# A change to a kernel

A Trainium2 kernel in raw Bass. Each change is traced through the code before it is run; then its result is given, and at the end why.

## The inputs

From the reference program:

~~~python
kernel_name = 'mk_seq_preln_d1_jaxref_r8_125019'
_drawn_inputs = setup_inputs
def setup_inputs(seed: int=0):
    np.random.seed(seed)
    _w = jnp.asarray
    def _L0_attn_setup():
        import jax, jax.numpy as jnp
        import numpy as np
        B, S, HID = (1, 256, 512)
        NH, NKV = (32, 8)
        HD = HID // NH
        GROUPS = NH // NKV
        ROPE_THETA = 10000.0
        def _rope_cos_sin(seq_len, head_dim, dtype=jnp.float32):
            inv_freq = 1.0 / ROPE_THETA ** (jnp.arange(0, head_dim, 2, dtype=jnp.float32) / head_dim)
            t = jnp.arange(seq_len, dtype=jnp.float32)
            freqs = jnp.outer(t, inv_freq)
            emb = jnp.concatenate([freqs, freqs], axis=-1)
            return (jnp.cos(emb).astype(dtype), jnp.sin(emb).astype(dtype))
        def _rotate_half(x):
            x1, x2 = jnp.split(x, 2, axis=-1)
            return jnp.concatenate([-x2, x1], axis=-1)
        def _apply_rope(x, cos, sin):
            return x * cos[None, None] + _rotate_half(x) * sin[None, None]
        key = jax.random.key(seed)
        k1, k2, k3, k4, k5 = jax.random.split(key, 5)
        return {'hidden_states': jax.random.normal(k1, (B, S, HID), jnp.float32), 'Wq': jax.random.normal(k2, (NH * HD, HID), jnp.float32) * 0.02, 'Wk': jax.random.normal(k3, (NKV * HD, HID), jnp.float32) * 0.02, 'Wv': jax.random.normal(k4, (NKV * HD, HID), jnp.float32) * 0.02, 'Wo': jax.random.normal(k5, (HID, NH * HD), jnp.float32) * 0.02}
    _L0_attn_in = _L0_attn_setup()
    def _L0_ffn_setup():
        import jax, jax.numpy as jnp
        import numpy as np
        HIDDEN = 512
        INTER = 1376
        key = jax.random.key(seed)
        k0, k1, k2, k3 = jax.random.split(key, 4)
        scale_h = 1.0 / np.sqrt(HIDDEN)
        scale_i = 1.0 / np.sqrt(INTER)
        return {'x': jax.random.normal(k0, (4, 32, HIDDEN), dtype=jnp.float32), 'w_gate': jax.random.normal(k1, (INTER, HIDDEN), dtype=jnp.float32) * scale_h, 'w_up': jax.random.normal(k2, (INTER, HIDDEN), dtype=jnp.float32) * scale_h, 'w_down': jax.random.normal(k3, (HIDDEN, INTER), dtype=jnp.float32) * scale_i}
    _L0_ffn_in = _L0_ffn_setup()
    _d = {'L0_attn_hidden_states': _L0_attn_in['hidden_states'], 'L0_attn_Wq': _L0_attn_in['Wq'], 'L0_attn_Wk': _L0_attn_in['Wk'], 'L0_attn_Wv': _L0_attn_in['Wv'], 'L0_attn_Wo': _L0_attn_in['Wo'], 'L0_ffn_w_gate': _L0_ffn_in['w_gate'], 'L0_ffn_w_up': _L0_ffn_in['w_up'], 'L0_ffn_w_down': _L0_ffn_in['w_down']}
    _x0 = _d['L0_attn_hidden_states']
    _d['L0_attn_hidden_states'] = jax.random.normal(jax.random.fold_in(jax.random.key(seed), 1), (2, 1024, 512), dtype=_x0.dtype)
    del _x0
    return _d
def setup_inputs(seed=0):
    import zlib
    import numpy as np
    out = dict(_drawn_inputs(seed))
    spreads = {}
    factors = {'L0_attn_Wq': 8.0, 'L0_attn_Wk': 8.0, 'L0_attn_Wv': 2.691, 'L0_attn_Wo': 2.788}
    for name, (base, spread) in spreads.items():
        noise = np.random.default_rng([zlib.crc32(name.encode()), seed]).standard_normal(out[name].shape)
        drawn = base * np.exp(spread * noise) if base else spread * noise
        out[name] = jnp.asarray(drawn.astype(out[name].dtype))
    for name, factor in factors.items():
        out[name] = (out[name] * factor).astype(out[name].dtype)
    return out
~~~

## The kernel

This version passes the check below. Parts that the changes do not touch are left out, as marked.

~~~python
from contextlib import ExitStack
import concourse.bass as bass
from concourse import mybir
ALU = mybir.AluOpType
ACT = mybir.ActivationFunctionType
F32 = mybir.dt.float32
F32R = mybir.dt.float32r
BF16 = mybir.dt.bfloat16
P = 128
HID = 512
KT = HID // P
BATCH, SEQ = 2, 1024
TOK = BATCH * SEQ
# ... lines 14 to 16 left out
HD = HID // NH
GH = NH // NKV
QROWS, KROWS = NH * HD, NKV * HD
QK = QROWS + KROWS
QKV = QK + KROWS
# ... lines 22 to 24 left out
STACK = 6 * HD
STACKM = STACK + PARTS
INTER = 1376
IT = -(-INTER // P)
# ... lines 29 to 31 left out
def wait(engine, sem, value):
    if not (isinstance(value, int) and value <= 0):
        engine.wait_ge(sem, value)
# ... lines 35 to 42 left out
    engine.affine_select(out=tensor[:, :], in_=tensor[:, :], compare_op=ALU.not_equal, fill=1.0, base=0,
                         pattern=[[-1, P]], channel_multiplier=1).then_inc(sem, 1)
# ... lines 45 to 56 left out
def phase_a(nc, x, wqkv_t, cos_t, sin_t, q_parts, k_parts, v_all):
    with ExitStack() as ctx:
        def sb(name, shape, dt):
            return ctx.enter_context(nc.sbuf_tensor(name, shape, dt))
        def ps(name, shape):
            return ctx.enter_context(nc.psum_tensor(name, shape, F32))
        def sem(name):
            return ctx.enter_context(nc.semaphore(name))
        w_raw = sb("a_w_raw", [P, KT, QKV], F32)
        w_hi = sb("a_w_hi", [P, KT, QKV], F32R)
        w_lo = sb("a_w_lo", [P, KT, QKV], F32R)
# ... lines 68 to 76 left out
        xn = sb("a_xn", [P, 2, HID], F32)
        xn_hi = sb("a_xn_hi", [P, 2, HID], F32R)
        xn_lo = sb("a_xn_lo", [P, 2, HID], F32R)
# ... lines 80 to 93 left out
        w_hi_ready = sem("a_w_hi_ready")
        w_lo_ready = sem("a_w_lo_ready")
# ... lines 96 to 101 left out
        xn_hi_done = sem("a_xn_hi_done")
        passed = sem("a_passed")
        xn_lo_done = sem("a_xn_lo_done")
# ... lines 105 to 114 left out
        block = ctx.enter_context(nc.Block())
        def tok(t):
            return bass.ds(t * P, P)
        def store(engine, b):
            for done in (part0_done, part1_done, part2_done):
                engine.wait_ge(done, ST * (b + 1))
            for m in range(PARTS):
                at = bass.ds(b * SEQ, SEQ)
                engine.dma_start(q_parts[m, b * QROWS:(b + 1) * QROWS, :].rearrange("(c p) t -> p c t", p=P),
                                 parts[:, m, 0:QROWS // P, at]).then_inc(parts_out, 16)
                engine.dma_start(k_parts[m, b * KROWS:(b + 1) * KROWS, :],
                                 parts[:, m, QROWS // P, at]).then_inc(parts_out, 16)
        @block.sync
        def _(sp):
            sp.dma_start(x_in[:, 0, :], x[0:P, :]).then_inc(x_loaded[0], 16)
            sp.dma_start(x_in[:, 1, :], x[P:2 * P, :]).then_inc(x_loaded[1], 16)
            sp.dma_start(w_raw[:, :, :], wqkv_t.rearrange("(k p) n -> p k n", p=P)).then_inc(weights_in, 16)
            for b in range(BATCH):
                sp.dma_start(cos[:, b * ST:(b + 1) * ST, :], cos_t.rearrange("(t p) d -> p t d", p=P)).then_inc(tables_in, 16)
                sp.dma_start(sin[:, b * ST:(b + 1) * ST, :], sin_t.rearrange("(t p) d -> p t d", p=P)).then_inc(tables_in, 16)
            def load(t, s):
                sp.wait_ge(xn_done, t - 1)
                sp.dma_start(x_in[:, s, :], x[tok(t), :]).then_inc(x_loaded[s], 16)
            with sp.Fori(1, TT // 2) as pair:
                load(2 * pair, 0)
                load(2 * pair + 1, 1)
            store(sp, 1)
            sp.wait_ge(parts_out, 16 * 2 * PARTS * BATCH)
        @block.gpsimd
        def _(pool):
            identity(pool, pool_const, ident, 0)
            pool.memset(eps[:, :], EPS).then_inc(pool_const, 1)
            pool.memset(v_all[:, :, :, :], 1.0).then_inc(ones_set, 1)
            def add(t, s):
                pool.wait_ge(cos_done, t + 1)
                pool.wait_ge(sin_done, 2 * t + 2)
                wait(pool, rt_done, t - 1)
                pool.tensor_tensor(roped[:, s, :], by_cos[:, s, :], by_sin[:, s, :], ALU.add).then_inc(roped_done, 1)
            def last_part(t, s):
                pool.wait_ge(part1_done, t + 1)
                pool.tensor_tensor(parts[:, 2, :, tok(t)], rest[:, s, :].rearrange("p (c t) -> p c t", c=QKT),
                                   parts[:, 1, :, tok(t)], ALU.subtract).then_inc(part2_done, 1)
            def step(t, s):
                if exists(t - 2):
                    last_part(t - 2, s)
                if exists(t):
                    add(t, s)
            over_tiles(pool, step)
        @block.scalar
        def _(act):
# ... lines 165 to 168 left out
            def hi(t, s):
                act.wait_ge(xt_done, t + 1)
                wait(act, qkv_done, t - 1)
                act.activation(xn_hi[:, s, :], xt_ps[:, s, :], ACT.Copy).then_inc(xn_hi_done, 1)
            def values(t, s):
                act.wait_ge(sin_done, 2 * t + 2)
                src = qkv_ps[:, s, QK:QKV].rearrange("p (g d) -> p g d", d=HD)
# ... lines 176 to 208 left out
        def _(dve):
# ... lines 210 to 226 left out
            def lo(t, s):
# ... lines 228 to 230 left out
            def rotate(t, s):
# ... lines 232 to 240 left out
                for a, b in ((0, half), (half, 0)):
                    dve.tensor_tensor(to[:, :, a:a + half], heads[:, :, b:b + half],
                                      sin[:, bass.ds(t, 1), a:a + half].to_broadcast([P, n, half]),
                                      ALU.mult).then_inc(sin_done, 1)
            def remainder(t, s):
# ... lines 246 to 248 left out
                dve.tensor_tensor(rest[:, s, :].rearrange("p (c t) -> p c t", c=QKT),
                                  rt_ps[:, 0:QK].rearrange("p (c t) -> p c t", c=QKT),
                                  parts[:, 0, :, tok(t)], ALU.subtract).then_inc(rest_done, 1)
            def step(t, s):
# ... lines 253 to 257 left out
                if isinstance(t, int) and t == -2:
                    for k in range(KT):
                        dve.wait_ge(w_hi_ready, k + 1)
                        dve.tensor_tensor(w_lo[:, k, :], w_raw[:, k, :], w_hi[:, k, :].bitcast(F32),
                                          ALU.subtract).then_inc(w_lo_ready, 1)
# ... lines 263 to 269 left out
        def _(pe):
            def x_transposes(t, s):
                pe.wait_ge(xn_done, t + 1)
                wait(pe, xn_lo_done, t - 1)
                for k in range(KT):
                    mm = pe.transpose(xt_ps[:, s, k * P:(k + 1) * P], xn[:, s, k * P:(k + 1) * P], ident[:, :])
                mm.then_inc(xt_done, 1)
            def products(t, s):
                pe.wait_ge(xn_hi_done, t + 1)
                pe.wait_ge(xn_lo_done, t + 1)
# ... lines 280 to 282 left out
                for c0, c1 in ((0, QROWS), (QROWS, QKV)):
                    n = 0
                    for k in range(KT):
                        for a, w in ((xn_hi, w_hi), (xn_hi, w_lo), (xn_lo, w_hi)):
                            mm = pe.matmul(qkv_ps[:, s, c0:c1], a[:, s, k * P:(k + 1) * P], w[:, k, c0:c1],
                                           start=(n == 0), stop=(n == 3 * KT - 1))
                            n += 1
                mm.then_inc(qkv_done, 1)
            def r_transposes(t, s):
                pe.wait_ge(roped_done, t + 1)
                wait(pe, rest_done, t)
                for c in range(QKT):
                    mm = pe.transpose(rt_ps[:, c * P:(c + 1) * P], roped[:, s, c * P:(c + 1) * P], ident[:, :])
                mm.then_inc(rt_done, 1)
            def step(t, s):
# ... lines 298 to 301 left out
                if exists(t):
                    if isinstance(t, int) and t == 0:
                        pe.wait_ge(w_lo_ready, KT)
# ... lines 305 to 307 left out
def phase_b(nc, q_parts, k_parts, v_all, o_rows):
# ... lines 309 to 317 left out
    ERING = 3
# ... lines 319 to 366 left out
    with ExitStack() as ctx:
        def sb(name, shape, dt):
            return ctx.enter_context(nc.sbuf_tensor(name, shape, dt))
        def ps(name, shape, dt=F32):
            return ctx.enter_context(nc.psum_tensor(name, shape, dt))
        def sem(name):
            return ctx.enter_context(nc.semaphore(name))
# ... lines 374 to 397 left out
        turned = sem("b_turned")
# ... lines 399 to 407 left out
        block = ctx.enter_context(nc.Block())
# ... lines 409 to 411 left out
        def _(sp):
            def load(g):
                done = stack_in[g.slot]
                rows = 0
                for m in range(PARTS):
                    copies = PARTS - m
                    for r in range(copies):
                        sp.dma_start(q_stack[g.slot][rows + r * HD:rows + (r + 1) * HD, :, :],
                                     q_parts[m, bass.ds(g.n * GH * HD, GH * HD), :].rearrange("(h d) t -> d h t", d=HD)
                                     ).then_inc(done, 16)
                        sp.dma_start(k_stack[g.slot][rows + r * HD:rows + (r + 1) * HD, :],
                                     k_parts[r, bass.ds(g.n * HD, HD), :]).then_inc(done, 16)
                    rows += copies * HD
                sp.dma_start(v_here[g.slot][:, :, :], v_all[:, bass.ds(g.n, 1), :, :].rearrange("p a j d -> p (a j) d")
                             ).then_inc(done, 16)
            def neg_rows(g):
                sp.wait_ge(turn_copied, g.n + 1)
                for m in range(PARTS):
                    sp.dma_start(q_stack[g.slot][STACK + m:STACK + m + 1, :, :].rearrange("m h (i t) -> m (h i) t", t=P),
                                 neg_max_t[m * UNITS:(m + 1) * UNITS, :]).then_inc(neg_in, 16)
            def store(g, hf):
                sp.wait_ge(o_copied, 2 * g.n + hf + 1)
                sp.dma_start(o_rows[bass.ds(g.n, 1), :, hf * HALF:(hf + 1) * HALF].rearrange("a p t -> (a p) t"),
                             o_sb[:, hf, :]).then_inc(o_stored[hf], 16)
            def step(g):
                if g.has(2):
                    wait(sp, pv_done, NC * g.n)
                    load(g.next(2))
                if not (isinstance(g.n, int) and g.n == 0):
                    store(g.next(-1), 1)
                store(g, 0)
                if g.has(1):
                    neg_rows(g.next(1))
            load(At(0, 0))
            load(At(0, 1))
            neg_rows(At(0, 0))
            over_groups(sp, step)
            store(At(0, NG - 1), 1)
            sp.wait_ge(o_stored[0], 16 * NG)
            sp.wait_ge(o_stored[1], 16 * NG)
        @block.gpsimd
        def _(pool):
# ... lines 454 to 465 left out
            def split(g):
                mx, rs, ng = maxima[:, g.slot, :], max_rest, neg_max
                base = SPLIT * g.n
                pool.wait_ge(max_read, UNITS * (g.n + 1))
                wait_apart(pool, turned, g.n, pool_passed)
                pool.tensor_scalar(ng[:, 0, :], mx, -1.0, None, ALU.mult).then_inc(neg_done, 1)
                wait_apart(pool, neg_done, base + 1, pool_passed)
                pool.tensor_tensor(rs[:, 0, :], mx, ng[:, 0, :], ALU.add).then_inc(neg_done, 1)
                wait_apart(pool, neg_done, base + 2, pool_passed)
                pool.tensor_scalar(ng[:, 1, :], rs[:, 0, :], -1.0, None, ALU.mult).then_inc(neg_done, 1)
                wait_apart(pool, neg_done, base + 3, pool_passed)
                pool.tensor_tensor(rs[:, 1, :], rs[:, 0, :], ng[:, 1, :], ALU.add).then_inc(neg_done, 1)
                wait_apart(pool, neg_done, base + 4, pool_passed)
                pool.tensor_scalar(ng[:, 2, :], rs[:, 1, :], -1.0, None, ALU.mult).then_inc(neg_done, 1)
# ... lines 480 to 484 left out
        @block.scalar
        def _(act):
            def copy_turn(g):
                act.wait_ge(turned, g.n + 1)
                wait(act, neg_in, 16 * PARTS * g.n)
                act.activation(neg_max_t[:, :], turn_ps, ACT.Copy).then_inc(turn_copied, 1)
            def copy_o(g, hf):
                act.wait_ge(pv_done, NC * g.n + (NC if hf else ST // 2))
                wait(act, o_stored[hf], 16 * g.n)
                act.activation(o_sb[:, hf, :], o_ps[:, :], ACT.Copy).then_inc(o_copied, 1)
            def step(g):
                for c in range(NC):
# ... lines 497 to 506 left out
                    if c == 1 and not (isinstance(g.n, int) and g.n == 0):
# ... lines 508 to 513 left out
        @block.vector
        def _(dve):
            dve.wait_ge(mask_set, 2)
            def unit(g, u):
                i, h = unit_of(u)
                w = P * (i + 1)
                b0 = HALF * banks_of(u)[0]
                dve.wait_ge(scores_max, UNITS * g.n + u + 1)
                wait_apart(dve, max_read, UNITS * g.n + u - 3, dve_passed)
                dve.tensor_tensor_reduce(masked[:, u % 4, 0:w], max_ps[:, b0:b0 + w], mask[:, SEQ - w:], 1.0, NEG,
                                         ALU.add, ALU.max, maxima[:, g.slot, h * ST + i:h * ST + i + 1]).then_inc(max_read, 1)
            for u in range(UNITS):
                unit(At(0, 0), u)
            for u in range(AHEAD):
                unit(At(0, 1), u)
            def step(g):
                for here in PLAN:
                    for kind, by, u in here:
                        if kind == "u" and g.has(by):
                            unit(g.next(by), u)
            over_groups(dve, step)
        @block.tensor
        def _(pe):
            def stacked(g):
                pe.wait_ge(stack_in[g.slot], 16 * LOADS * (g.turn + 1))
            def max_scores(g, u):
# ... lines 540 to 547 left out
                for k0 in range(0, w, HALF):
                    n = min(HALF, w - k0)
                    mm = pe.matmul(max_ps[:, b0 + k0:b0 + k0 + n], q_stack[g.slot][0:STACK, h, i * P:(i + 1) * P],
                                   k_stack[g.slot][0:STACK, k0:k0 + n], start=True, stop=True)
                mm.then_inc(scores_max, 1)
            def turn(g, after):
                pe.wait_ge(neg_done, SPLIT * (g.n + 1))
                if after is not None:
                    pe.wait_ge(max_read, UNITS * after.n + TURN - 1)
                pe.transpose(turn_ps, neg_max[:, :, :].rearrange("p m u -> p (m u)"), ident[:, :]).then_inc(turned, 1)
            def exp_scores(g, c, h):
# ... lines 559 to 564 left out
                mm = pe.matmul(exp_ps[:, i % ERING, 0:w], k_stack[g.slot][0:STACKM, j * P:(j + 1) * P],
                               q_stack[g.slot][0:STACKM, h, q0:q0 + w], start=True, stop=c not in DIAG)
                if c in DIAG:
                    mm = pe.matmul(exp_ps[:, i % ERING, 0:P], ident[:, :], future[:, :], start=False, stop=True)
                mm.then_inc(scores_exp, 1)
            def times_values(g, c):
# ... lines 571 to 576 left out
                for h in range(GH):
                    mm = pe.matmul(o_ps[h * 2 * HD:(h + 1) * 2 * HD, o0:o0 + w], v_here[g.slot][:, j, :],
                                   probs[:, c % PRING, h, 0:w], start=(j == 0), stop=(j == (hf + 1) * ST // 2 - 1),
                                   skip_group_check=True)
                mm.then_inc(pv_done, 1)
            def step(g):
                for c in range(NC):
# ... lines 584 to 592 left out
                    elif not (isinstance(g.n, int) and g.n == 0):
# ... lines 594 to 598 left out
                max_scores(At(0, 0), u)
            for u in range(TURN):
                max_scores(At(0, 1), u)
            turn(At(0, 0), At(0, 1))
            for u in range(TURN, AHEAD):
                max_scores(At(0, 1), u)
# ... lines 605 to 617 stand in the diff
            return ctx.enter_context(nc.sbuf_tensor(name, shape, dt))
        def ps(name, shape):
            return ctx.enter_context(nc.psum_tensor(name, shape, F32))
        def sem(name):
            return ctx.enter_context(nc.semaphore(name))
        w_raw = sb("c_w_raw", [P, KT, HID], F32)
# ... lines 624 to 629 stand in the diff
        rsum = sb("c_rsum", [P, 2, NH], F32)
        attn = sb("c_attn", [P, 2, HID], F32)
        attn_hi = sb("c_attn_hi", [P, 2, HID], F32R)
        attn_lo = sb("c_attn_lo", [P, 2, HID], F32R)
        x1_sb = sb("c_x1_sb", [P, 2, HID], F32)
        stats = sb("c_stats", [P, 2, 6], F32)
# ... lines 636 to 638 left out
        xn = sb("c_xn", [P, 2, HID], F32)
        xt_sb = sb("c_xt_sb", [P, 2, HID], F32)
        ot_ps = ps("c_ot_ps", [P, 2, 1024])
        at_ps = ps("c_at_ps", [P, HID])
        y_ps = ps("c_y_ps", [P, HID])
        xt_ps = ps("c_xt_ps", [P, HID])
# ... lines 645 to 650 left out
        w_hi_ready = sem("c_w_hi_ready")
        w_lo_ready = sem("c_w_lo_ready")
# ... lines 653 to 659 left out
        x1_done = sem("c_x1_done")
        stats_done = sem("c_stats_done")
        var_done = sem("c_var_done")
        std_done = sem("c_std_done")
        rstd_done = sem("c_rstd_done")
        xn_done = sem("c_xn_done")
# ... lines 666 to 672 stand in the diff
        def twice(s, t):
            return 16 * (t // 2 + 1) if isinstance(t, int) else 8 * (t - s) + 16
        @block.sync
        def _(sp):
            def load_o(t, s):
                wait(sp, ot_done, t - 1)
                if isinstance(t, int):
                    b, i = t // ST, t % ST
                    sp.dma_start(o_in[:, s, :, :], o_rows[b * NKV:(b + 1) * NKV, :, i * P:(i + 1) * P].rearrange("g p t -> p g t")
                                 ).then_inc(o_loaded[s], 16)
                else:
                    sp.dma_start(o_in[:, s, :, :], o_rows[bass.ds(t // ST * NKV, NKV), :, bass.ds(t % ST * P, P)].rearrange("g p t -> p g t")
                                 ).then_inc(o_loaded[s], 16)
            def load_x(t, s):
                wait(sp, x1_done, t - XRING + 1)
                sp.dma_start(x_in[:, bass.ds(t % XRING, 1), :].rearrange("p a n -> p (a n)"), x[tok(t), :]).then_inc(x_loaded[s], 16)
            def step(t, s):
                if exists(t + 2):
                    load_o(t + 2, s)
                    load_x(t + 2, s)
                if isinstance(t, int) and t == -1:
                    sp.dma_start(w_raw[:, :, :], wo_t.rearrange("(k p) n -> p k n", p=P)).then_inc(w_in, 16)
            over_tiles(sp, step)
            for s in range(2):
                sp.wait_ge(x1_stored[s], 8 * TT)
                sp.wait_ge(xt_stored[s], 8 * TT)
        @block.gpsimd
# ... lines 700 to 705 stand in the diff
            def hi(t, s):
                act.wait_ge(at_done, t + 1)
                wait(act, y_done, t - 1)
                act.activation(attn_hi[:, s, :], at_ps[:, :], ACT.Copy).then_inc(attn_hi_done, 1)
            def std_of(t, s):
                act.wait_ge(var_done, t + 1)
                wait(act, rstd_done, t - 1)
                act.activation(std[:, s, :], mean_var[:, s, 1:2], ACT.Sqrt, bias=eps[:, :]).then_inc(std_done, 1)
            def out(t, s):
                act.wait_ge(xt_done, t + 1)
                if isinstance(t, int):
# ... lines 717 to 719 left out
                act.activation(xt_sb[:, s, :], xt_ps[:, :], ACT.Copy).then_inc(xt_copied, 1)
            def store_x1(t, s):
                act.wait_ge(x1_done, t + 1)
                act.dma_start(x1[tok(t), :], x1_sb[:, s, :]).then_inc(x1_stored[s], 16)
            def store_xt(t, s):
                act.wait_ge(xt_copied, t + 1)
                act.dma_start(xn_t[:, tok(t)].rearrange("(k p) t -> p k t", p=P),
                              xt_sb[:, s, :].rearrange("p (k t) -> p k t", k=KT)).then_inc(xt_stored[s], 16)
            def step(t, s):
                if exists(t + 1):
                    hi(t + 1, 1 - s)
# ... lines 731 to 737 stand in the diff
                    std_of(t, s)
                    store_x1(t, s)
                if exists(t - 1):
                    store_xt(t - 1, 1 - s)
            over_tiles(act, step)
        @block.vector
        def _(dve):
            def divide(t, s):
# ... lines 746 to 748 left out
                rows = ot_ps[:, s, :].rearrange("p (h r) -> p h r", r=2 * HD)
                dve.reciprocal(rsum[:, s, :].unsqueeze(2), rows[:, :, HD:HD + 1]).then_inc(rsum_done, 1)
                dve.wait_ge(rsum_done, t + 1)
                dve.tensor_tensor(attn[:, s, :].rearrange("p (h d) -> p h d", d=HD), rows[:, :, 0:HD],
                                  rsum[:, s, :].unsqueeze(2).to_broadcast([P, NH, HD]), ALU.mult).then_inc(attn_done, 1)
            def lo(t, s):
                dve.wait_ge(attn_hi_done, t + 1)
                dve.tensor_tensor(attn_lo[:, s, :], at_ps[:, :], attn_hi[:, s, :].bitcast(F32),
                                  ALU.subtract).then_inc(attn_lo_done, 1)
            def residual(t, s):
                dve.wait_ge(y_done, t + 1)
                dve.wait_ge(x_loaded[s], twice(s, t))
                if isinstance(t, int):
# ... lines 762 to 765 left out
                dve.tensor_tensor(x1_sb[:, s, :], y_ps[:, :], x_in[:, bass.ds(t % XRING, 1), :].rearrange("p a n -> p (a n)"), ALU.add).then_inc(x1_done, 1)
# ... lines 767 to 771 left out
            def normalise(t, s):
# ... lines 773 to 776 left out
                dve.tensor_scalar(xn[:, s, :], x1_sb[:, s, :], mean_var[:, s, 0:1], rstd[:, s, :],
                                  ALU.subtract, ALU.mult).then_inc(xn_done, 1)
            def step(t, s):
                if exists(t + 2):
                    divide(t + 2, s)
                if exists(t + 1):
# ... lines 783 to 789 stand in the diff
            over_tiles(dve, step)
        @block.tensor
        def _(pe):
            def o_transposes(t, s):
                pe.wait_ge(o_loaded[s], twice(s, t))
                wait(pe, attn_done, t - 1)
                for g in range(NKV):
                    mm = pe.transpose(ot_ps[:, s, g * P:(g + 1) * P], o_in[:, s, g, :], ident[:, :])
                mm.then_inc(ot_done, 1)
            def a_transposes(t, s):
                pe.wait_ge(attn_done, t + 1)
                wait(pe, attn_lo_done, t)
                for k in range(KT):
                    mm = pe.transpose(at_ps[:, k * P:(k + 1) * P], attn[:, s, k * P:(k + 1) * P], ident[:, :])
                mm.then_inc(at_done, 1)
            def products(t, s):
# ... lines 806 to 808 left out
                for k in range(KT):
                    for a, w in ((attn_hi, w_hi), (attn_hi, w_lo), (attn_lo, w_hi)):
                        mm = pe.matmul(y_ps[:, :], a[:, s, k * P:(k + 1) * P], w[:, k, :],
                                       start=(n == 0), stop=(n == 3 * KT - 1))
                        n += 1
                mm.then_inc(y_done, 1)
            def x_transposes(t, s):
                pe.wait_ge(xn_done, t + 1)
                wait(pe, xt_copied, t)
                for k in range(KT):
                    mm = pe.transpose(xt_ps[:, k * P:(k + 1) * P], xn[:, s, k * P:(k + 1) * P], ident[:, :])
                mm.then_inc(xt_done, 1)
            def step(t, s):
# ... lines 822 to 824 left out
                    a_transposes(t + 1, 1 - s)
                if exists(t):
                    if isinstance(t, int) and t == 0:
                        pe.wait_ge(w_lo_ready, KT)
                    products(t, s)
                if exists(t - 1):
# ... lines 831 to 840 stand in the diff
        def sb(name, shape, dt):
            return ctx.enter_context(nc.sbuf_tensor(name, shape, dt))
        def ps(name, shape):
# ... lines 844 to 868 stand in the diff
        xn_lo_done = sem("d_xn_lo_done")
        g_done = sem("d_g_done")
        u_done = sem("d_u_done")
        gate_done = sem("d_gate_done")
        prod_done = sem("d_prod_done")
        h_hi_done = sem("d_h_hi_done")
# ... lines 875 to 1012 stand in the diff
                r = rows(i)
# ... lines 1014 to 1051 stand in the diff
    x1 = nc.dram_tensor("x1", [TOK, HID], F32, kind="Internal").ap()
    xn_t = nc.dram_tensor("xn_t", [HID, TOK], F32, kind="Internal").ap()
# ... lines 1054 to 1061 stand in the diff
    import concourse.bacc as bacc
    from concourse.bass_utils import run_bass_kernel_spmd
    inv_freq = (1.0 / np.float32(10000.0) ** (np.arange(0, HD, 2, dtype=np.float32) / np.float32(HD))).astype(np.float32)
    angle = np.outer(np.arange(SEQ, dtype=np.float32), inv_freq).astype(np.float32)
    cos_t = np.concatenate([np.cos(angle), np.cos(angle)], axis=1).astype(np.float32)
    sin_t = np.concatenate([-np.sin(angle), np.sin(angle)], axis=1).astype(np.float32)
    def turned(w):
        return np.ascontiguousarray(np.asarray(w).T)
    arrays = {
# ... lines 1071 to 1078 stand in the diff
    }
    nc = bacc.Bacc("TRN2", target_bir_lowering=False, num_devices=1)
    args = [nc.dram_tensor(f"in_{name}", a.shape, mybir.dt.from_np(a.dtype), kind="ExternalInput").ap()
            for name, a in arrays.items()]
    out = nc.dram_tensor("out_0", (TOK, HID), F32, kind="ExternalOutput").ap()
    transformer_layer(nc, *args, out)
    r = run_bass_kernel_spmd(nc, [{f"in_{name}": a for name, a in arrays.items()}], core_ids=[0])
    return r.results[0]["out_0"].reshape(BATCH, SEQ, HID)
~~~

## The check

Each version is built for the chip and then run in the instruction-level simulator with its race detector on. The run must end, and the outputs must be finite and agree with the reference within bounds. A version can fail by a data race, a semaphore race, a deadlock, NaN or inf, wrong values, a read of memory that it has not written, or a refusal by the build. The simulator fills memory that was never written with NaN and refuses most reads of bytes that still belong to an earlier tile.

## Change 1, to the kernel above

~~~diff
--- before.py
+++ after.py
@@ -605,13 +605,19 @@
             over_groups(pe, step)
             times_values(At(0, NG - 1), NC - 2)
             times_values(At(0, NG - 1), NC - 1)
-def split_weights(act, dve, k, raw, hi, lo, hi_ready, lo_ready):
-    if act is not None:
-        act.activation(hi, raw, ACT.Copy).then_inc(hi_ready, 1)
-    if dve is not None:
-        dve.wait_ge(hi_ready, k + 1)
-        dve.tensor_tensor(lo, raw, hi.bitcast(F32), ALU.subtract).then_inc(lo_ready, 1)
-def phase_c(nc, x, wo_t, o_rows, x1, xn_t):
+def split_weights(pool, pieces, loaded, hi_ready, lo_ready):
+    def load(k):
+        wait(pool, lo_ready, k - 1)
+        pool.dma_start(pieces[k][1], pieces[k][0]).then_inc(loaded[k % 2], 16)
+    load(0)
+    for k, (_, raw, hi, lo) in enumerate(pieces):
+        if k + 1 < len(pieces):
+            load(k + 1)
+        pool.wait_ge(loaded[k % 2], 16 * (k // 2 + 1))
+        pool.tensor_copy(hi, raw).then_inc(hi_ready, 1)
+        pool.wait_ge(hi_ready, k + 1)
+        pool.tensor_tensor(lo, raw, hi.bitcast(F32), ALU.subtract).then_inc(lo_ready, 1)
+def phase_c(nc, x, wo_t, o_rows, x1, xn_t, wgu_t, w_up):
     XRING = 4
     with ExitStack() as ctx:
         def sb(name, shape, dt):
@@ -624,6 +630,7 @@
         w_hi = sb("c_w_hi", [P, KT, HID], F32R)
         w_lo = sb("c_w_lo", [P, KT, HID], F32R)
         ident = sb("c_ident", [P, P], F32)
+        up_raw = sb("c_up_raw", [P, 2, INTER], F32)
         eps = sb("c_eps", [P, 1], F32)
         o_in = sb("c_o_in", [P, 2, NKV, P], F32)
         x_in = sb("c_x_in", [P, XRING, HID], F32)
@@ -666,7 +673,9 @@
         xt_done = sem("c_xt_done")
         xt_copied = sem("c_xt_copied")
         passed = sem("c_passed")
-        sp_passed = sem("c_sp_passed")
+        up_loaded = [sem(f"c_up_loaded{s}") for s in range(2)]
+        up_hi_ready = sem("c_up_hi_ready")
+        up_lo_ready = sem("c_up_lo_ready")
         block = ctx.enter_context(nc.Block())
         def tok(t):
             return bass.ds(t * P, P)
@@ -700,6 +709,9 @@
         def _(pool):
             identity(pool, pool_const, ident, 0)
             pool.memset(eps[:, :], EPS).then_inc(pool_const, 1)
+            up_hi, up_lo = w_up
+            split_weights(pool, [(wgu_t[k * P:(k + 1) * P, :], up_raw[:, k % 2, :], up_hi[:, k, :], up_lo[:, k, :])
+                                 for k in range(2 * KT)], up_loaded, up_hi_ready, up_lo_ready)
         @block.scalar
         def _(act):
             act.wait_ge(pool_const, 3)
@@ -731,7 +743,7 @@
                 if isinstance(t, int) and t == -1:
                     act.wait_ge(w_in, 16)
                     for k in range(KT):
-                        split_weights(act, None, k, w_raw[:, k, :], w_hi[:, k, :], None, w_hi_ready, None)
+                        act.activation(w_hi[:, k, :], w_raw[:, k, :], ACT.Copy).then_inc(w_hi_ready, 1)
                 if exists(t - 1):
                     out(t - 1, 1 - s)
                 if exists(t):
@@ -783,7 +795,9 @@
                     lo(t + 1, 1 - s)
                 if isinstance(t, int) and t == -1:
                     for k in range(KT):
-                        split_weights(None, dve, k, w_raw[:, k, :], w_hi[:, k, :], w_lo[:, k, :], w_hi_ready, w_lo_ready)
+                        dve.wait_ge(w_hi_ready, k + 1)
+                        dve.tensor_tensor(w_lo[:, k, :], w_raw[:, k, :], w_hi[:, k, :].bitcast(F32),
+                                          ALU.subtract).then_inc(w_lo_ready, 1)
                 if exists(t):
                     residual(t, s)
                     normalise(t, s)
@@ -831,10 +845,11 @@
                     x_transposes(t - 1, 1 - s)
             pe.wait_ge(pool_const, 2)
             over_tiles(pe, step)
-def phase_d(nc, wg_t, wu_t, wd_t, x1, xn_t, out):
+def phase_d(nc, w_up, wd_t, x1, xn_t, out):
     CT = 4
     CW = CT * P
     NCH = TT // CT
+    SPLIT_AT = 4
     def rows(i):
         return min(P, INTER - i * P)
     with ExitStack() as ctx:
@@ -844,25 +859,24 @@
             return ctx.enter_context(nc.psum_tensor(name, shape, F32))
         def sem(name):
             return ctx.enter_context(nc.semaphore(name))
-        w_raw = sb("d_w_raw", [P, 2, INTER], F32)
-        wg = [sb(f"d_wg_{n}", [P, KT, INTER], F32R) for n in ("hi", "lo")]
-        wu = [sb(f"d_wu_{n}", [P, KT, INTER], F32R) for n in ("hi", "lo")]
-        wd = [sb(f"d_wd_{n}", [P, IT, HID], F32R) for n in ("hi", "lo")]
-        xn = sb("d_xn", [P, 1, KT, CW], F32)
-        xn_hi = sb("d_xn_hi", [P, KT, CW], F32R)
-        xn_lo = sb("d_xn_lo", [P, KT, CW], F32R)
-        x1_in = sb("d_x1_in", [P, CT, HID], F32)
+        up_hi, up_lo = w_up
+        wd_raw = sb("d_wd_raw", [P, 2, HID], F32)
+        wd_hi = sb("d_wd_hi", [P, IT, HID], F32R)
+        wd_lo = sb("d_wd_lo", [P, IT, HID], F32R)
+        xn_hi = sb("d_xn_hi", [P, 2, KT, CW], F32R)
+        xn_raw = sb("d_xn_raw", [P, KT, CW], F32)
+        xn_lo = sb("d_xn_lo", [P, 2, KT, CW], F32R)
+        y_sb = sb("d_y_sb", [P, CT, HID], F32)
         gate = sb("d_gate", [P, 2, CW], F32)
-        prod = sb("d_prod", [P, 1, CW], F32)
+        prod = sb("d_prod", [P, CW], F32)
         h_hi = sb("d_h_hi", [P, 2, CW], F32R)
         h_lo = sb("d_h_lo", [P, 2, CW], F32R)
-        out_sb = sb("d_out_sb", [P, 2, HID], F32)
         g_ps = ps("d_g_ps", [P, 2, CW])
         u_ps = ps("d_u_ps", [P, 2, CW])
         y_ps = ps("d_y_ps", [P, CT, HID])
-        w_loaded = [sem(f"d_w_loaded{s}") for s in range(2)]
-        w_hi_ready = sem("d_w_hi_ready")
-        w_lo_ready = sem("d_w_lo_ready")
+        wd_loaded = [sem(f"d_wd_loaded{s}") for s in range(2)]
+        wd_hi_ready = sem("d_wd_hi_ready")
+        wd_lo_ready = sem("d_wd_lo_ready")
         xn_in = sem("d_xn_in")
         x1_loaded = sem("d_x1_loaded")
         xn_hi_done = sem("d_xn_hi_done")
@@ -875,138 +889,119 @@
         h_lo_done = sem("d_h_lo_done")
         y_step = sem("d_y_step")
         out_done = sem("d_out_done")
-        out_stored = [sem(f"d_out_stored{s}") for s in range(2)]
-        steps = []
-        for k in range(KT):
-            for w_dram, w in ((wg_t, wg), (wu_t, wu)):
-                steps.append((w_dram[k * P:(k + 1) * P, :], P, INTER, w[0][:, k, :], w[1][:, k, :]))
-        for i in range(0, IT - 1, 2):
-            steps.append((wd_t[i * P:(i + 2) * P, :].rearrange("(a p) n -> p a n", p=P), P, 2 * HID,
-                          wd[0][:, i:i + 2, :].rearrange("p a n -> p (a n)"), wd[1][:, i:i + 2, :].rearrange("p a n -> p (a n)")))
-        r = rows(IT - 1)
-        steps.append((wd_t[(IT - 1) * P:INTER, :], r, HID, wd[0][0:r, IT - 1, :], wd[1][0:r, IT - 1, :]))
-        W_GU = 2 * KT
+        out_stored = sem("d_out_stored")
         block = ctx.enter_context(nc.Block())
+        def over_chunks(engine, chunk):
+            chunk(0)
+            with engine.Fori(1, NCH - 1) as c:
+                chunk(c)
+            chunk(NCH - 1)
+        def is_first(c):
+            return isinstance(c, int) and c == 0
+        def has_next(c):
+            return not isinstance(c, int) or c + 1 < NCH
+        def slot(tensor, c, k):
+            if isinstance(c, int):
+                return tensor[:, c % 2, k, :]
+            return tensor[:, bass.ds(c % 2, 1), k, :].rearrange("p a t -> p (a t)")
+        def two_back(n, i):
+            return n if i == 0 and IT % 2 else n - 1
         @block.sync
         def _(sp):
-            def load_w(k):
-                src, r, n, _, _ = steps[k]
-                wait(sp, w_lo_ready, k - 1)
-                dst = w_raw[0:r, k % 2, 0:n]
-                if len(src.shape) == 3:
-                    dst = dst.rearrange("p (a n) -> p a n", a=2)
-                sp.dma_start(dst, src).then_inc(w_loaded[k % 2], 16)
             def load_xn(c):
                 wait(sp, xn_lo_done, KT * c)
-                sp.dma_start(xn[:, 0, :, :], xn_t[:, bass.ds(c * CW, CW)].rearrange("(k p) t -> p k t", p=P)).then_inc(xn_in, 16)
+                sp.dma_start(xn_raw[:, :, :], xn_t[:, bass.ds(c * CW, CW)].rearrange("(k p) t -> p k t", p=P)).then_inc(xn_in, 16)
             def load_x1(c):
-                wait(sp, out_done, CT * c)
-                sp.dma_start(x1_in[:, :, :], x1[bass.ds(c * CW, CW), :].rearrange("(a p) n -> p a n", p=P)).then_inc(x1_loaded, 16)
+                wait(sp, out_stored, 16 * CT * c)
+                sp.dma_start(y_sb[:, :, :], x1[bass.ds(c * CW, CW), :].rearrange("(a p) n -> p a n", p=P)).then_inc(x1_loaded, 16)
             def store(c):
                 for a in range(CT):
                     sp.wait_ge(out_done, CT * c + a + 1)
-                    sp.dma_start(out[bass.ds(c * CW + a * P, P), :], out_sb[:, a % 2, :]).then_inc(out_stored[a % 2], 16)
-            load_w(0)
-            load_w(1)
+                    sp.dma_start(out[bass.ds(c * CW + a * P, P), :], y_sb[:, a, :]).then_inc(out_stored, 16)
+            def chunk(c):
+                if has_next(c):
+                    load_xn(c + 1)
+                if not is_first(c):
+                    store(c - 1)
+                load_x1(c)
             load_xn(0)
-            for k in range(2, len(steps)):
-                load_w(k)
-            load_x1(0)
-            load_xn(1)
-            with sp.Fori(0, NCH - 2) as c:
-                store(c)
-                load_x1(c + 1)
-                load_xn(c + 2)
-            store(NCH - 2)
-            load_x1(NCH - 1)
+            over_chunks(sp, chunk)
             store(NCH - 1)
-            sp.wait_ge(out_stored[0], 16 * NCH * CT // 2)
-            sp.wait_ge(out_stored[1], 16 * NCH * CT // 2)
+            sp.wait_ge(out_stored, 16 * CT * NCH)
+        @block.gpsimd
+        def _(pool):
+            split_weights(pool, [(wd_t[i * P:i * P + rows(i), :], wd_raw[0:rows(i), i % 2, :],
+                                  wd_hi[0:rows(i), i, :], wd_lo[0:rows(i), i, :]) for i in range(IT)],
+                          wd_loaded, wd_hi_ready, wd_lo_ready)
         @block.scalar
         def _(act):
-            def weight(k):
-                src, r, n, hi, _ = steps[k]
-                act.wait_ge(w_loaded[k % 2], 16 * (k // 2 + 1))
-                act.activation(hi, w_raw[0:r, k % 2, 0:n], ACT.Copy).then_inc(w_hi_ready, 1)
-            def split_xn(c):
+            def split_xn(c, k):
                 act.wait_ge(xn_in, 16 * (c + 1))
-                wait(act, u_done, IT * c)
-                for k in range(KT):
-                    act.activation(xn_hi[:, k, :], xn[:, 0, k, :], ACT.Copy).then_inc(xn_hi_done, 1)
+                wait(act, u_done, IT * (c - 1))
+                act.activation(slot(xn_hi, c, k), xn_raw[:, k, :], ACT.Copy).then_inc(xn_hi_done, 1)
             def silu(c, i):
                 n = IT * c + i
                 r = rows(i)
                 act.wait_ge(g_done, n + 1)
-                wait(act, prod_done, n - 1)
+                wait(act, prod_done, two_back(n, i))
                 act.activation(gate[0:r, i % 2, :], g_ps[0:r, i % 2, :], ACT.Silu).then_inc(gate_done, 1)
             def hi(c, i):
                 n = IT * c + i
                 r = rows(i)
                 act.wait_ge(prod_done, n + 1)
-                wait(act, y_step, n - 1)
-                act.activation(h_hi[0:r, i % 2, :], prod[0:r, 0, :], ACT.Copy).then_inc(h_hi_done, 1)
-            for k in range(W_GU):
-                weight(k)
-            split_xn(0)
-            for k in range(W_GU, len(steps)):
-                weight(k)
+                wait(act, y_step, two_back(n, i))
+                act.activation(h_hi[0:r, i % 2, :], prod[0:r, :], ACT.Copy).then_inc(h_hi_done, 1)
             def chunk(c):
                 for i in range(IT):
                     silu(c, i)
                     if i >= 1:
                         hi(c, i - 1)
-                hi(c, IT - 1)
-            chunk(0)
-            with act.Fori(1, NCH) as c:
-                split_xn(c)
-                chunk(c)
+                    elif not is_first(c):
+                        hi(c - 1, IT - 1)
+                    if has_next(c) and 0 <= i - SPLIT_AT < KT:
+                        split_xn(c + 1, i - SPLIT_AT)
+            for k in range(KT):
+                split_xn(0, k)
+            over_chunks(act, chunk)
+            hi(NCH - 1, IT - 1)
         @block.vector
         def _(dve):
-            def weight(k):
-                src, r, n, hi, lo = steps[k]
-                split_weights(None, dve, k, w_raw[0:r, k % 2, 0:n], hi, lo, w_hi_ready, w_lo_ready)
-            def split_xn(c):
-                for k in range(KT):
-                    dve.wait_ge(xn_hi_done, KT * c + k + 1)
-                    dve.tensor_tensor(xn_lo[:, k, :], xn[:, 0, k, :], xn_hi[:, k, :].bitcast(F32),
-                                      ALU.subtract).then_inc(xn_lo_done, 1)
+            def split_xn(c, k):
+                dve.wait_ge(xn_hi_done, KT * c + k + 1)
+                wait(dve, u_done, IT * (c - 1))
+                dve.tensor_tensor(slot(xn_lo, c, k), xn_raw[:, k, :], slot(xn_hi, c, k).bitcast(F32),
+                                  ALU.subtract).then_inc(xn_lo_done, 1)
             def product(c, i):
                 n = IT * c + i
                 r = rows(i)
                 dve.wait_ge(gate_done, n + 1)
                 dve.wait_ge(u_done, n + 1)
                 wait(dve, h_lo_done, n)
-                dve.tensor_tensor(prod[0:r, 0, :], u_ps[0:r, i % 2, :], gate[0:r, i % 2, :], ALU.mult).then_inc(prod_done, 1)
+                dve.tensor_tensor(prod[0:r, :], u_ps[0:r, i % 2, :], gate[0:r, i % 2, :], ALU.mult).then_inc(prod_done, 1)
             def lo(c, i):
                 n = IT * c + i
                 r = rows(i)
                 dve.wait_ge(h_hi_done, n + 1)
-                dve.tensor_tensor(h_lo[0:r, i % 2, :], prod[0:r, 0, :], h_hi[0:r, i % 2, :].bitcast(F32),
+                wait(dve, y_step, two_back(n, i))
+                dve.tensor_tensor(h_lo[0:r, i % 2, :], prod[0:r, :], h_hi[0:r, i % 2, :].bitcast(F32),
                                   ALU.subtract).then_inc(h_lo_done, 1)
             def add(c):
                 dve.wait_ge(x1_loaded, 16 * (c + 1))
                 dve.wait_ge(y_step, IT * (c + 1))
                 for a in range(CT):
-                    if isinstance(c, int):
-                        wait(dve, out_stored[a % 2], 16 * (c * CT // 2 + a // 2))
-                    else:
-                        dve.wait_ge(out_stored[a % 2], 16 * (c * (CT // 2) + a // 2))
-                    dve.tensor_tensor(out_sb[:, a % 2, :], y_ps[:, a, :], x1_in[:, a, :], ALU.add).then_inc(out_done, 1)
-            for k in range(W_GU):
-                weight(k)
-            split_xn(0)
-            for k in range(W_GU, len(steps)):
-                weight(k)
+                    dve.tensor_tensor(y_sb[:, a, :], y_ps[:, a, :], y_sb[:, a, :], ALU.add).then_inc(out_done, 1)
             def chunk(c):
                 for i in range(IT):
                     product(c, i)
+                    if i == 0 and not is_first(c):
+                        add(c - 1)
                     lo(c, i)
-            chunk(0)
-            add(0)
-            with dve.Fori(1, NCH) as c:
-                split_xn(c)
-                chunk(c)
-                add(c)
+                    if has_next(c) and 0 <= i - SPLIT_AT < KT:
+                        split_xn(c + 1, i - SPLIT_AT)
+            for k in range(KT):
+                split_xn(0, k)
+            over_chunks(dve, chunk)
+            add(NCH - 1)
         @block.tensor
         def _(pe):
             def up(c, i, w, bank, done):
@@ -1014,38 +1009,37 @@
                 n = 0
                 for k in range(KT):
                     cols = slice(i * P, i * P + r)
-                    for a, b in ((w[0], xn_hi), (w[0], xn_lo), (w[1], xn_hi)):
-                        mm = pe.matmul(bank[0:r, i % 2, :], a[:, k, cols], b[:, k, :], start=(n == 0), stop=(n == 3 * KT - 1))
+                    if i == 0:
+                        pe.wait_ge(xn_lo_done, KT * c + k + 1)
+                    for a, b in ((up_hi, xn_hi), (up_hi, xn_lo), (up_lo, xn_hi)):
+                        mm = pe.matmul(bank[0:r, i % 2, :], a[:, KT * w + k, cols], slot(b, c, k), start=(n == 0), stop=(n == 3 * KT - 1))
                         n += 1
                 mm.then_inc(done, 1)
             def down(c, i):
                 r = rows(i)
                 pe.wait_ge(h_lo_done, IT * c + i + 1)
+                if is_first(c):
+                    pe.wait_ge(wd_lo_ready, i + 1)
                 if i == 0:
                     wait(pe, out_done, CT * c)
                 for a in range(CT):
                     toks = slice(a * P, (a + 1) * P)
-                    for n, (h, w) in enumerate(((h_hi, wd[0]), (h_hi, wd[1]), (h_lo, wd[0]))):
+                    for n, (h, w) in enumerate(((h_hi, wd_hi), (h_hi, wd_lo), (h_lo, wd_hi))):
                         mm = pe.matmul(y_ps[:, a, :], h[0:r, i % 2, toks], w[0:r, i, :],
                                        start=(i == 0 and n == 0), stop=(i == IT - 1 and n == 2))
                 mm.then_inc(y_step, 1)
-            def chunk(c, first=False):
-                pe.wait_ge(xn_lo_done, KT * (c + 1))
+            def chunk(c):
                 for i in range(IT):
-                    n = IT * c + i
-                    wait(pe, prod_done, n - 1)
-                    up(c, i, wg, g_ps, g_done)
-                    up(c, i, wu, u_ps, u_done)
+                    wait(pe, prod_done, two_back(IT * c + i, i))
+                    up(c, i, 0, g_ps, g_done)
+                    up(c, i, 1, u_ps, u_done)
                     if i >= 1:
-                        if first and i == 1:
-                            pe.wait_ge(w_lo_ready, len(steps))
                         down(c, i - 1)
-                down(c, IT - 1)
-            pe.wait_ge(w_lo_ready, W_GU)
-            chunk(0, True)
-            with pe.Fori(1, NCH) as c:
-                chunk(c)
-def transformer_layer(nc, x, wqkv_t, wo_t, wg_t, wu_t, wd_t, cos_t, sin_t, out):
+                    elif not is_first(c):
+                        down(c - 1, IT - 1)
+            over_chunks(pe, chunk)
+            down(NCH - 1, IT - 1)
+def transformer_layer(nc, x, wqkv_t, wo_t, wgu_t, wd_t, cos_t, sin_t, out):
     q_parts = nc.dram_tensor("q_parts", [PARTS, BATCH * QROWS, SEQ], BF16, kind="Internal").ap()
     k_parts = nc.dram_tensor("k_parts", [PARTS, BATCH * KROWS, SEQ], BF16, kind="Internal").ap()
     o_rows = nc.dram_tensor("o_rows", [NG, P, SEQ], F32, kind="Internal").ap()
@@ -1054,8 +1048,9 @@
     with nc.sbuf_tensor("v_all", [P, NG, ST, 2 * HD], F32) as v_all:
         phase_a(nc, x, wqkv_t, cos_t, sin_t, q_parts, k_parts, v_all)
         phase_b(nc, q_parts, k_parts, v_all, o_rows)
-    phase_c(nc, x, wo_t, o_rows, x1, xn_t)
-    phase_d(nc, wg_t, wu_t, wd_t, x1, xn_t, out)
+    with nc.sbuf_tensor("up_hi", [P, 2 * KT, INTER], F32R) as up_hi, nc.sbuf_tensor("up_lo", [P, 2 * KT, INTER], F32R) as up_lo:
+        phase_c(nc, x, wo_t, o_rows, x1, xn_t, wgu_t, (up_hi, up_lo))
+        phase_d(nc, (up_hi, up_lo), wd_t, x1, xn_t, out)
 def kernel(L0_attn_hidden_states, L0_attn_Wq, L0_attn_Wk, L0_attn_Wv, L0_attn_Wo, L0_ffn_w_gate, L0_ffn_w_up,
            L0_ffn_w_down):
     import numpy as np
@@ -1071,8 +1066,7 @@
         "x": np.ascontiguousarray(np.asarray(L0_attn_hidden_states).reshape(TOK, HID)),
         "wqkv_t": turned(np.concatenate([np.asarray(L0_attn_Wq), np.asarray(L0_attn_Wk), np.asarray(L0_attn_Wv)], axis=0)),
         "wo_t": turned(L0_attn_Wo),
-        "wg_t": turned(L0_ffn_w_gate),
-        "wu_t": turned(L0_ffn_w_up),
+        "wgu_t": np.concatenate([turned(L0_ffn_w_gate), turned(L0_ffn_w_up)], axis=0),
         "wd_t": turned(L0_ffn_w_down),
         "cos_t": cos_t,
         "sin_t": sin_t,
~~~

### Trace

1. Hunks in order.
- `split_weights` becomes a pool-only pipeline with load, hi copy and lo subtraction.
- Phase C gains `up_raw` and semaphores `up_loaded`, `up_hi_ready`, `up_lo_ready`; it loses `sp_passed`. Its pool block splits `wgu_t` into outer tensors `up_hi`, `up_lo`. The `wo` split is inlined on act and dve.
- Phase D drops `w_raw`, `wg`, `wu`, `wd`, `x1_in`, `out_sb`. It gains `wd_raw`, `wd_hi`, `wd_lo`, two-slot `xn_hi`/`xn_lo`, `xn_raw`, `y_sb`, and one `out_stored`.
- Every phase D engine now runs `over_chunks`, with the last tile's `hi` and `down`, and the `add`, moved into the next chunk.
- The entry function concatenates gate and up weights and holds `up_hi`/`up_lo` across C and D.

2. Space. `up_hi` and `up_lo` take 8*1376*4 = 44032 bytes each, 88064 together. Phase D adds 4096 (`wd_raw`), 45056 (`wd_hi`, `wd_lo`), 32768 (`xn_hi`, `xn_lo`), 8192 (`xn_raw`), 8192 (`y_sb`), 4096 (`gate`), 2048 (`prod`), 8192 (`h_hi`, `h_lo`). The total is 200704 bytes. The Trainium skill's SBUF page gives about 208 KiB usable, so about 12 KiB remain. Phase C adds roughly 76 KiB to 88064 and is smaller. PSUM in D is 2+2+4 = 8 banks, as before.

3. `split_weights` by hand. `load(0)` and `load(1)` wait for -1 and 0, so both are skipped. At k=1, `load(2)` waits `lo_ready` >= 1, so piece 0 has been fully read. At k=7, no load follows, and the wait is `loaded[1]` >= 64, the fourth load of slot 1. Each slot has its own semaphore, and a slot's next load starts only after the previous one was consumed. The subtraction reads `hi` after `pool.wait_ge(hi_ready, k + 1)`, which also answers the pool-core warning. All operands are in SBUF, and source and destination of the DMA are both F32, so no cast occurs.

4. Does phase D read `up_hi` before it is complete? PE has no wait on `up_lo_ready`; the order rests on the end of phase C's `nc.Block()`. The same boundary orders x-side data such as the scalar engine's `v_all` writes in phase A against phase B's loads. That is the structure used, though the Trainium skill does not say what a Block exit emits. Indices agree: gate pieces are 0..3 and up pieces 4..7, read as `KT * w + k`. The removed `sp_passed` appears in no printed phase C line, and the sp block is printed whole.

5. SP in phase D. NCH is 16/4 = 4, so chunks are 0, loop 1 and 2, then 3. Chunk 0: `load_xn(1)` waits `xn_lo_done` >= 4, then `load_x1(0)`. Chunk 1: `load_xn(2)` waits 8, `store(0)` waits `out_done` 1..4, `load_x1(1)` waits `out_stored` >= 64. At that point exactly four stores have been issued, so 64 means all landed. Chunk 3 has no further xn load; the final wait is 256 for 16 stores. The shared semaphore is only ever awaited at its full issued sum, so partial completions cannot mislead it.

6. Two-slot xn. For chunk 2, slot 0 is rewritten during chunk 1 at i=4..7. `split_xn(2, k)` waits `u_done` >= 11, which means every chunk 0 gate and up product is finished. Act waits `xn_in` >= 48, supplied at the start of SP's chunk 1. DVE follows `xn_hi_done` >= 8+k+1, and PE waits `xn_lo_done` >= 4*c+k+1 at i=0. The `xn_raw` reload waits for all four lo steps. These are ordered.

7. Slot reuse where IT = 11 is odd. Tile 10 and the next chunk's tile 0 both use slot 0. `two_back(n, 0)` returns n, so for n=11 PE waits `prod_done` >= 11, covering tile 10. For i=1, n=12, the wait is 11; for i=2, n=13, it is 12, covering n-2. `gate`, `h_hi` and `h_lo` use the same function against their consumers. Single-slot `prod` waits `h_lo_done` >= n.

8. Does the chunk boundary deadlock? With n=11: PE `up(1,0)` needs `prod_done` 11 and xn of chunk 1, both made in chunk 0. Act `silu(1,0)` follows, then `hi(0,10)`; DVE `lo(0,10)`, then `product(1,0)`. PE `down(0,10)` gives `y_step` 11, DVE `add(0)` raises `out_done` to 4, and `lo(1,0)` waits `h_hi_done` 12 and `y_step` 11. Then `down(1,0)` waits `out_done` >= 4. Each wait is met by an earlier item, so no cycle exists. `add` reads and writes the same `y_sb` elements after `x1_loaded`, and PE stays off `y_ps` until `out_done`.

9. The `wd` pieces. The removed code waited `w_lo_ready` >= `len(steps)` before any down product. Now the only guard is `if is_first(c): pe.wait_ge(wd_lo_ready, i + 1)`. In chunk 0, PE calls `down(0, 0)` through `down(0, 9)`, waiting 1 up to 10. Where is tile 10 of chunk 0? It is called from the Fori body by `down(c - 1, IT - 1)`, with c a loop value. `is_first` is `isinstance(c, int) and c == 0`; for the expression `c - 1` the first test is false even on the trip where its value is 0. No wait for 11 is emitted.

10. Could another edge order piece 10? Pool writes `wd_hi[0:96, 10, :]` and `wd_lo[0:96, 10, :]`, raising `wd_hi_ready` and `wd_lo_ready` to 11. Apart from pool itself, nobody waits on either above 10. PE's other waits in `down` are `h_lo_done` and `out_done`, from DVE, and neither act nor DVE waits on pool in phase D. `down(3, 10)` gets no wait either, since 3 is not first. The pool's piece 10 writes are thus unordered with every PE read of them.

11. Would values suffer? Pool has eleven small pieces, while PE goes through all of chunk 0's matmuls first, so piece 10 has probably landed in simulated time. Numbers would then be finite and right. The missing edge remains on every schedule.

12. Weighing. Space, slots, xn ring and output path close. The cross-phase `up_hi` read leans on the Block boundary. The one open fault is the unguarded read of `wd_hi`/`wd_lo` tile 10 by PE against pool's write, which a race detector should report as a data race. NaN from early reading is less likely, given the timing. The forecast is a data race.

Verdict before the run: it fails with a data race (chance of passing: 7 in 100).

### Result

The version failed with a data race.

~~~text
RaceCondition: Single-core race (core 0)
READ(d_wd_hi) without proper synchronization with prior op WRITE(d_wd_hi) which is Pool instruction #189, but this READ is only synchronized with Pool instructions through #188.
Prior Instruction I-7372 :  PL TensorCopy wait:S[d_wd_loaded0]>=96 out=[dt.float32r@d_wd_hi_set+5120:[[5632, 96], [1, 512]]] in=[dt.float32@d_wd_raw_set:[[1024, 96], [1, 512]]]  update:S[d_wd_hi_ready]++1
Current Instruction I-8539 :  PE Matmult wait:S[d_h_lo_done]>=R[PE_tmp_8536] out=[dt.float32@d_y_ps_set:[[2048, 128], [1, 512]]] in=[dt.float32r@d_wd_hi_set+5120:[[5632, 96], [1, 512]], dt.float32r@d_h_hi_set:[[1024, 96], [1, 128]]] start_tensor_calc=False stop_tensor_calc=False tile_size=(128, 128) tile_position=(0, 0) 
~~~

## Trying a fix

Step 9 found this fault. In the message, offset 5120 is 10 * 512, tile 10, with 96 rows; the write I-7372 is Pool #189, and the read I-8539 waits only `h_lo_done`. The repair must supply `wd_lo_ready` >= 11 in every `down` of tile 10.

~~~diff
--- before.py
+++ after.py
@@ -1019,5 +1019,5 @@
                 r = rows(i)
                 pe.wait_ge(h_lo_done, IT * c + i + 1)
-                if is_first(c):
+                if is_first(c) or i == IT - 1:
                     pe.wait_ge(wd_lo_ready, i + 1)
                 if i == 0:
~~~

The wait for 11 now stands before each `down` of tile 10. Pool raises `wd_lo_ready` to 11 after both writes of that piece, and tiles 0 to 9 keep their chunk 0 waits. The count never falls, so repeated waits pass, and pool depends on no phase D engine, so no cycle arises. No memory is added. The remaining risk is a hidden fault in the later chunks, whose rings and counts close on recounting. Chance of passing: 90 in 100.

The patched version passed the check.

The patched version passed, so the missing wait was the only fault this check reported. It was not run on a chip. The patch cures the fault: `wd_lo_ready` reaches 11 only after both halves of tile 10 are written. From chunk 1 on, the wait is repeated in every chunk but can hold PE back only at its first use. The text before the patch asked for it in "every `down` of tile 10", which is more than the fault needs: a wait before the first one alone would cover the later ones, since PE runs them after it. Splitting `wd` on pool beside the products stays, and the printed code shows no second place to mend.

## Why change 1 failed

The deciding rule, from the Trainium skill's architecture page, is that engines synchronize only through semaphores. Before the change, `pe.wait_ge(w_lo_ready, len(steps))` stood ahead of the first `down`, so all later chunks were covered by it too.

A chip has the same missing edge: with a late Pool, PE would read whatever those bytes held before the weights, though the usual timing may hide it (not run).

The trace in hindsight. The forecast was right, by the right cause; steps 9 and 10 decided it, and both hold.

One sentence of step 1 is too wide: "Every phase D engine now runs `over_chunks`" does not hold for pool, whose phase D block is a single `split_weights` call; only sp, act, dve and pe run `over_chunks`. Its sentence on "the entry function" joins two functions: `kernel` concatenates the gate and up weights, and `transformer_layer` holds `up_hi` and `up_lo`. The forecast rests on neither. Step 11 ("has probably landed in simulated time") is a timing guess.

Step 4 left the `up_hi` read resting on the Block boundary. The patched version keeps that read unchanged and passes, which settles it for the checker only. It also keeps the slot, ring and output waits of steps 5 to 8.

To carry over. When a software-pipelined tail such as `down(c - 1, IT - 1)` moves into a loop body, check every guard that tests for a Python int 0: a loop expression fails it on the first trip, so the last piece of a once-only load can lose its wait.
